# A change to a kernel

A Trainium2 kernel in raw Bass for eight cores. Each change is traced through the code before it is run; then its result is given, and at the end why.

## The inputs

The reference program's inputs, by name, type and shape, before any split over the cores:

~~~text
dense_ctx: float32 [1024, 16]
ids: int32 [1024, 32]
tbl_0: float32 [12500, 64]
tbl_1: float32 [125000, 64]
tbl_2: float32 [1250, 64]
tbl_3: float32 [125000, 64]
tbl_4: float32 [125000, 64]
tbl_5: float32 [1000, 64]
tbl_6: float32 [1250, 64]
tbl_7: float32 [1000, 64]
tbl_8: float32 [1250, 64]
tbl_9: float32 [1250, 64]
tbl_10: float32 [12500, 64]
tbl_11: float32 [1000, 64]
tbl_12: float32 [1000, 64]
tbl_13: float32 [1000, 64]
tbl_14: float32 [12500, 64]
tbl_15: float32 [1250, 64]
tbl_16: float32 [12500, 64]
tbl_17: float32 [1250, 64]
tbl_18: float32 [1250, 64]
tbl_19: float32 [1250, 64]
tbl_20: float32 [1250, 64]
tbl_21: float32 [12500, 64]
tbl_22: float32 [12500, 64]
tbl_23: float32 [1000, 64]
tbl_24: float32 [1000, 64]
tbl_25: float32 [12500, 64]
tbl_26: float32 [1000, 64]
tbl_27: float32 [1000, 64]
tbl_28: float32 [1000, 64]
tbl_29: float32 [1250, 64]
tbl_30: float32 [1250, 64]
tbl_31: float32 [1000, 64]
W_top1: float32 [208, 512]
b_top1: float32 [512]
W_top2: float32 [512, 256]
b_top2: float32 [256]
W_top3: float32 [256, 1]
L0_rec_w0: float32 [128, 1024]
L0_rec_b0: float32 [128]
L0_rec_w1: float32 [128, 2048]
L0_rec_b1: float32 [128]
~~~

## The kernel

This version passes the check below.

~~~python
from contextlib import ExitStack
import numpy as np
import concourse.bass as bass
from concourse import mybir
F32 = mybir.dt.float32
F32R = mybir.dt.float32r
I32 = mybir.dt.int32
ALU = mybir.AluOpType
ACT = mybir.ActivationFunctionType
AXIS = mybir.AxisListType
CORES = 8
P = 128
FIELDS = 32
DIM = 64
HID = 64
DIRECT = 64
OUT = HID + DIRECT
N = 512
SPT = N // DIM
HALF = FIELDS // 2
GATHERS = FIELDS * SPT // P
X_ROWS = 2 * FIELDS
GROUPS = P // FIELDS
RIGHTS = FIELDS // GROUPS
UNIT = RIGHTS // 2
LEFTS = HID // FIELDS
PLAIN = (0, 0)
SPLIT = ((0, UNIT), (1, 0), (1, UNIT))
NSPLIT = len(SPLIT)
FIRST = 1
OTHERS = slice(0, NSPLIT, 2)
LEFT0_STEP = 4
X_SLOTS = 3
OTHER_SLOTS = 2
STACK_SLOTS = 2
PAIR_TILES = 2
ALONE = 2 * PAIR_TILES
ALONE_EARLY = 2
SETS = ((2, 3, 4), (5, 6, 7))
SET_AT = (2, 8)
PAIR_ROWS = HALF * PAIR_TILES
STACK = 3 * PAIR_ROWS
EARLY_GATHERS = 12
EARLY_WRITES = 8
KIND_ALONE = UNIT
KIND_STACK = UNIT + 1
FIRST_KINDS = UNIT + 1
KINDS = FIRST_KINDS + PAIR_TILES
def build(nc, ids, table, w0_pairs, w0_stacks, w1_blocks, W_top1, W_top2, columns, dense, out):
    S = dense.shape[1]
    DENSE = dense.shape[0]
    TILES = S // SPT
    H1, H2 = W_top1.shape[1], W_top2.shape[1]
    M1, M2 = H1 // P, H2 // P
    LOW = DIRECT + DENSE
    assert FIELDS * 2 == HID == DIM and HALF * SPT == P and TILES % PAIR_TILES == 0
    assert M1 == 2 * LEFTS and M2 == 2 and LOW <= P and TILES > EARLY_GATHERS > EARLY_WRITES
    x_dram = nc.dram_tensor("x_rows", (TILES, X_ROWS, N), F32, kind="Internal").ap()
    with ExitStack() as ctx:
        def sb(name, shape, dt=F32):
            return ctx.enter_context(nc.sbuf_tensor(name, shape, dt))
        def ps(name, shape):
            return ctx.enter_context(nc.psum_tensor(name, shape, F32))
        def sem(name):
            return ctx.enter_context(nc.semaphore(name))
        id_base = sb("id_base", [P, GATHERS * TILES + GATHERS], I32)
        table_rows = sb("table_rows", [P, GATHERS * TILES], I32)
        rows = sb("rows", [P, TILES, GATHERS, DIM])
        xrot = sb("xrot", [P, X_SLOTS, RIGHTS, N])
        xoth = sb("xoth", [P, OTHER_SLOTS, N])
        xlow = sb("xlow", [P, N])
        xhigh = sb("xhigh", [P, N])
        z0 = sb("z0", [P, UNIT, N])
        za = sb("za", [P, 2, N])
        zq = sb("zq", [P, N])
        zqh = sb("zqh", [P, N], F32R)
        zql = sb("zql", [P, N], F32R)
        zps = sb("zps", [P, STACK_SLOTS, N], F32R)
        zp = sb("zp", [P, UNIT, N])
        z = sb("z", [P, NSPLIT, UNIT, N])
        zh = sb("zh", [P, NSPLIT, UNIT, N], F32R)
        zl = sb("zl", [P, NSPLIT, UNIT, N], F32R)
        sum_low = sb("sum_low", [P, S])
        sum_high = sb("sum_high", [P, S])
        w0 = sb("w0", [P, KINDS, OUT])
        wp = sb("wp", [P, PAIR_TILES, OUT], F32R)
        w1p = sb("w1p", [P, UNIT, OUT])
        w1h = sb("w1h", [P, NSPLIT, UNIT, OUT], F32R)
        w1l = sb("w1l", [P, NSPLIT, UNIT, OUT], F32R)
        cols = sb("cols", [P, columns.shape[1]])
        hA = sb("hA", [P, M1, S])
        hB = sb("hB", [P, M2, S])
        yrow = sb("yrow", [1, S])
        flat = z[:, :, :, :].rearrange("p i j n -> p i (j n)")
        w0_ab = flat[:, 1, 0:2 * FIRST_KINDS * OUT].rearrange("p (e k o) -> p e k o", e=2, k=FIRST_KINDS)
        w1s = flat[:, 2, 0:NSPLIT * UNIT * OUT].rearrange("p (i j o) -> p i j o", i=NSPLIT, j=UNIT)
        w0_st = hA[:, :, :].rearrange("p m s -> p (m s)").rearrange("p (e k o) -> p e k o", e=2, k=PAIR_TILES)
        flat_rows = rows[:, :, :, :].rearrange("p t g d -> p (t g d)")
        wA = flat_rows[:, 0:2 * H1].rearrange("p (k n) -> p k n", k=2)
        wB = flat_rows[:, 2 * H1:2 * H1 + M1 * H2].rearrange("p (m n) -> p m n", m=M1)
        bias0 = cols[:, 0:1]
        bias1 = cols[:, 1:2]
        biasA = cols[:, 2:2 + M1]
        biasB = cols[:, 2 + M1:2 + M1 + M2]
        wC = cols[:, 2 + M1 + M2:2 + M1 + 2 * M2]
        y0 = ps("y0", [P, N])
        other = ps("other", [P, N])
        y1 = ps("y1", [P, 2, N])
        topA = ps("topA", [P, 2 * LEFTS, N])
        left = topA[:, 0:LEFTS, :]
        ids_in = sem("ids_in")
        rows_known = sem("rows_known")
        gathered = [sem(f"gathered{t}") for t in range(TILES)]
        x_written = [sem(f"x_written{t}") for t in range(TILES)]
        w0_in = sem("w0_in")
        cols_in = sem("cols_in")
        w1_in = [sem(f"w1_in{i}") for i in range(2)]
        w1p_in = sem("w1p_in")
        top_in = sem("top_in")
        w0_stack_in = sem("w0_stack_in")
        w0_folded = sem("w0_folded")
        stack_folded = sem("stack_folded")
        wp_high = sem("wp_high")
        wp_low = sem("wp_low")
        w1_high = sem("w1_high")
        w1_low = sem("w1_low")
        x_start_in = [sem(f"x_start_in{h}") for h in range(2)]
        x_first_in = [sem(f"x_first_in{s}") for s in range(X_SLOTS)]
        x_second_in = [sem(f"x_second_in{s}") for s in range(X_SLOTS)]
        other_in = [sem(f"other_in{s}") for s in range(OTHER_SLOTS)]
        other_ready = sem("other_ready")
        alone_in = [sem(f"alone_in{t}") for t in range(ALONE)]
        alone_made = sem("alone_made")
        alone_late_made = sem("alone_late_made")
        set_in = sem("set_in")
        set_made = sem("set_made")
        set_high = sem("set_high")
        set_low = sem("set_low")
        stack_in = [sem(f"stack_in{s}") for s in range(STACK_SLOTS)]
        left_ready = [sem(f"left_ready{i}") for i in range(LEFTS)]
        z0_made = sem("z0_made")
        plain_made = sem("plain_made")
        z_made = [sem(f"z_made{i}") for i in range(NSPLIT)]
        z_high = [sem(f"z_high{i}") for i in range(NSPLIT)]
        z_low = [sem(f"z_low{i}") for i in range(NSPLIT)]
        l0_done = sem("l0_done")
        plain_done = sem("plain_done")
        high_done = [sem(f"high_done{i}") for i in range(NSPLIT)]
        low_done = [sem(f"low_done{i}") for i in range(NSPLIT)]
        direct_relu = sem("direct_relu")
        direct_summed = sem("direct_summed")
        last_relu = sem("last_relu")
        last_summed = sem("last_summed")
        hA_mm = sem("hA_mm")
        hA_ready = [sem(f"hA_ready{e}") for e in range(2)]
        hB_mm = sem("hB_mm")
        hB_ready = sem("hB_ready")
        y_mm = sem("y_mm")
        y_ready = sem("y_ready")
        y_out = sem("y_out")
        X_LOADS = GROUPS * 16
        OTHER_LOADS = GROUPS * 16
        STACK_LOADS = 3 * 16
        LEFT_PARTS = (2, 4)
        LOWER, UPPER = range(GROUPS // 2), range(GROUPS // 2, GROUPS)
        LAST = TILES - 1
        block = ctx.enter_context(nc.Block())
        def at_least(eng, s, value):
            if value > 0:
                eng.wait_ge(s, value)
        def view(ap, offset, dims):
            return bass.AP(ap.tensor, ap.offset + offset, [list(ap.ap[0])] + [list(d) for d in dims])
        def x_rows(t, row, dims):
            return bass.AP(x_dram.tensor, x_dram.offset + (t * X_ROWS + row) * N, [list(d) for d in dims])
        def set_pairs_before(k):
            return sum(len(s) for s in SETS[:k])
        def first_loads(t):
            return (t // X_SLOTS + (1 if t % X_SLOTS else 0)) * X_LOADS
        def second_loads(t):
            return (t // X_SLOTS + 1) * X_LOADS
        def load_x(eng, t, halves, groups=range(GROUPS)):
            s = t % X_SLOTS
            for h in halves:
                for g in groups:
                    src = x_rows(t, RIGHTS * g + UNIT * h, [[N, FIELDS], [1, UNIT * N]])
                    eng.dma_start(
                        xrot[FIELDS * g:FIELDS * (g + 1), s, UNIT * h:UNIT * (h + 1), :].rearrange("p j n -> p (j n)"),
                        src).then_inc((x_second_in if h else x_first_in)[s], 16)
        def load_start(eng, h, groups):
            n = UNIT // 2
            for g in groups:
                src = x_rows(0, RIGHTS * g + n * h, [[N, FIELDS], [1, n * N]])
                eng.dma_start(xrot[FIELDS * g:FIELDS * (g + 1), 0, n * h:n * (h + 1), :].rearrange("p j n -> p (j n)"),
                              src).then_inc(x_start_in[h], 16)
        def load_alone(eng, t):
            g = FIELDS * t
            for part, row in ((xlow, 0), (xhigh, HALF)):
                eng.dma_start(part[g:g + FIELDS, :],
                              x_rows(t, row, [[N, FIELDS], [1, N]])).then_inc(alone_in[t], 16)
        def write_x(eng, t, copy):
            dst = x_rows(t, copy * FIELDS, [[DIM, P], [HALF * N, GATHERS], [1, DIM]])
            eng.dma_start(dst, rows[:, t, :, :]).then_inc(x_written[t], 16)
        def load_other(eng, t, groups=range(GROUPS)):
            for g in groups:
                eng.dma_start(xoth[FIELDS * g:FIELDS * (g + 1), t % OTHER_SLOTS, :],
                              x_rows(t, LEFT0_STEP * g, [[N, FIELDS], [1, N]])).then_inc(other_in[t % OTHER_SLOTS], 16)
        @block.gpsimd
        def _(pool):
            pool.wait_ge(ids_in, 16)
            nc.gpsimd.tensor_tensor(
                table_rows[:].rearrange("p (t g) -> p t g", g=GATHERS),
                id_base[:, 0:GATHERS * TILES].rearrange("p (t g) -> p t g", g=GATHERS),
                view(id_base[:], GATHERS * TILES, [[0, TILES], [1, GATHERS]]),
                ALU.add).then_inc(rows_known, 1)
            pool.wait_ge(rows_known, 1)
            def gather(t, g):
                n = GATHERS * t + g
                pool.indirect_dma_start(
                    out=rows[:, t, g, :], out_offset=None, in_=table,
                    in_offset=bass.IndirectOffsetOnAxis(ap=table_rows[:, n:n + 1], axis=0),
                ).then_inc(gathered[t], 16)
            def low1(i, t):
                pool.wait_ge(z_high[i], t + 1)
                at_least(pool, low_done[i], t)
                nc.gpsimd.tensor_tensor(zl[:, i, :, :], z[:, i, :, :], zh[:, i, :, :].bitcast(F32),
                                        ALU.subtract).then_inc(z_low[i], 1)
            def products_alone_late():
                for t in range(ALONE):
                    pool.wait_ge(alone_in[t], 32)
                nc.gpsimd.tensor_tensor(za[:, 1, :], xlow[:], xhigh[:], ALU.mult).then_inc(alone_late_made, 1)
            def products_set(k):
                pool.wait_ge(set_in, 32 * set_pairs_before(k + 1))
                if k:
                    pool.wait_ge(set_high, k)
                    pool.wait_ge(set_low, k)
                mine = slice(0, PAIR_ROWS * len(SETS[k]))
                nc.gpsimd.tensor_tensor(zq[mine, :], xlow[mine, :], xhigh[mine, :], ALU.mult).then_inc(set_made, 1)
            def low_set(k):
                pool.wait_ge(set_high, k + 1)
                if k:
                    for s in range(STACK_SLOTS):
                        used = [n for n in range(SETS[0][0], SETS[k][0]) if n % STACK_SLOTS == s]
                        pool.wait_ge(stack_in[s], len(used) * STACK_LOADS)
                mine = slice(0, PAIR_ROWS * len(SETS[k]))
                nc.gpsimd.tensor_tensor(zql[mine, :], zq[mine, :], zqh[mine, :].bitcast(F32),
                                        ALU.subtract).then_inc(set_low, 1)
            for t in range(EARLY_GATHERS):
                for g in range(GATHERS):
                    gather(t, g)
            pool.wait_ge(alone_made, ALONE_EARLY)
            low1(FIRST, 0)
            gather(EARLY_GATHERS, 0)
            low1(0, 0)
            gather(EARLY_GATHERS, 1)
            products_alone_late()
            low1(2, 0)
            for t in range(1, TILES):
                if t in SET_AT:
                    products_set(SET_AT.index(t))
                low1(0, t)
                if t + EARLY_GATHERS < TILES:
                    gather(t + EARLY_GATHERS, 0)
                if t in SET_AT:
                    low_set(SET_AT.index(t))
                if t < LAST:
                    low1(1, t)
                if t + EARLY_GATHERS < TILES:
                    gather(t + EARLY_GATHERS, 1)
                if t < LAST:
                    low1(2, t)
        @block.sync
        def _(sp):
            sp.dma_start(id_base[:], ids).then_inc(ids_in, 16)
            def load_set(k):
                for m, n in enumerate(SETS[k]):
                    g = PAIR_ROWS * m
                    both = [[N, HALF], [X_ROWS * N, PAIR_TILES], [1, N]]
                    sp.dma_start(xlow[g:g + PAIR_ROWS, :], x_rows(PAIR_TILES * n, 0, both)).then_inc(set_in, 16)
                    sp.dma_start(xhigh[g:g + PAIR_ROWS, :], x_rows(PAIR_TILES * n, HALF, both)).then_inc(set_in, 16)
            def stack_pair(n):
                k = next(k for k, s in enumerate(SETS) if n in s)
                g = PAIR_ROWS * SETS[k].index(n)
                s = n % STACK_SLOTS
                sp.wait_ge(set_high, k + 1)
                sp.wait_ge(set_low, k + 1)
                if n > SETS[0][0] + 1:
                    sp.wait_ge(l0_done, PAIR_TILES * (n - 1))
                for part, source in enumerate((zqh, zqh, zql)):
                    sp.dma_start(zps[PAIR_ROWS * part:PAIR_ROWS * (part + 1), s, :].bitcast(F32),
                                 source[g:g + PAIR_ROWS, :].bitcast(F32)).then_inc(stack_in[s], 16)
            sp.wait_ge(gathered[0], 16 * GATHERS)
            write_x(sp, 0, 0)
            sp.wait_ge(x_written[0], 32)
            load_other(sp, 0, LOWER)
            load_start(sp, 0, LOWER)
            sp.wait_ge(gathered[1], 16 * GATHERS)
            for copy in range(2):
                write_x(sp, 1, copy)
            load_start(sp, 1, LOWER)
            load_alone(sp, 0)
            sp.wait_ge(x_written[1], 32)
            load_other(sp, 1, LOWER)
            load_x(sp, 1, [0], LOWER)
            load_alone(sp, 1)
            load_x(sp, 0, [1], LOWER)
            for t in range(2, 4):
                sp.wait_ge(gathered[t], 16 * GATHERS)
                for copy in range(2):
                    write_x(sp, t, copy)
            load_x(sp, 1, [1])
            sp.wait_ge(x_written[2], 32)
            sp.wait_ge(other_ready, 1)
            load_other(sp, 2)
            load_alone(sp, 2)
            sp.wait_ge(x_written[3], 32)
            load_alone(sp, 3)
            load_x(sp, 2, range(2))
            for t in range(4, EARLY_WRITES):
                sp.wait_ge(gathered[t], 16 * GATHERS)
                for copy in range(2):
                    write_x(sp, t, copy)
            for t in range(TILES):
                if t + EARLY_WRITES < TILES:
                    sp.wait_ge(gathered[t + EARLY_WRITES], 16 * GATHERS)
                    for copy in range(2):
                        write_x(sp, t + EARLY_WRITES, copy)
                if t + 1 in SET_AT:
                    k = SET_AT.index(t + 1)
                    for m in SETS[k]:
                        for u in range(PAIR_TILES * m, PAIR_TILES * (m + 1)):
                            sp.wait_ge(x_written[u], 32)
                    if k:
                        sp.wait_ge(set_made, k)
                    else:
                        sp.wait_ge(alone_made, ALONE_EARLY)
                        sp.wait_ge(alone_late_made, 1)
                    load_set(k)
                n = t // PAIR_TILES + 1
                if t % PAIR_TILES == 0 and ALONE <= PAIR_TILES * n < TILES:
                    stack_pair(n)
                if t + X_SLOTS < TILES:
                    u = t + X_SLOTS
                    sp.wait_ge(x_written[u], 32)
                    sp.wait_ge(other_ready, u - OTHER_SLOTS + 1)
                    load_other(sp, u)
                    sp.wait_ge(plain_made, 2 * (t + 1))
                    sp.wait_ge(z_made[1], t + 1)
                    load_x(sp, u, [0])
                    sp.wait_ge(z_made[0], t + 1)
                    sp.wait_ge(z_made[2], t + 1)
                    load_x(sp, u, [1])
                if t == TILES - X_SLOTS:
                    for u in range(TILES):
                        sp.wait_ge(x_written[u], 32)
                    sp.dma_start(sum_low[DIRECT:LOW, :], dense).then_inc(top_in, 16)
                    sp.dma_start(wA[0:LOW, 0, :], W_top1[0:LOW, :]).then_inc(top_in, 16)
                    sp.dma_start(wA[:, 1, :], W_top1[LOW:LOW + OUT, :]).then_inc(top_in, 16)
                    sp.dma_start(wB, W_top2.rearrange("(m p) n -> p m n", p=P)).then_inc(top_in, 16)
            sp.wait_ge(y_ready, 1)
            sp.dma_start(out.rearrange("b a -> a b"), yrow[0:1, :]).then_inc(y_out, 16)
            sp.wait_ge(y_out, 16)
        @block.scalar
        def _(act):
            def place_other(t):
                act.wait_ge(other_in[t % OTHER_SLOTS], (t // OTHER_SLOTS + 1) * OTHER_LOADS)
                at_least(act, z0_made, 2 * t)
                nc.scalar.activation(other[:], xoth[:, t % OTHER_SLOTS, :], ACT.Copy).then_inc(other_ready, 1)
            def hidden_out(t, i):
                act.wait_ge(l0_done, t + 1)
                if i == 0:
                    at_least(act, plain_made, 2 * t)
                    at_least(act, z_made[0], t)
                else:
                    at_least(act, z_made[1], t)
                    at_least(act, z_made[2], t)
                pieces = ((0, 0, HID), (HID, 0, HID)) if i == 0 else tuple(
                    (FIELDS * g, FIELDS * (1 - g % 2), FIELDS) for g in range(GROUPS))
                for dst, h, n in pieces:
                    nc.scalar.activation(left[dst:dst + n, i, :], y0[DIRECT + h:DIRECT + h + n, :], ACT.Relu,
                                         bias=bias0[DIRECT + h:DIRECT + h + n, :]).then_inc(left_ready[i], 1)
            def direct_out(t):
                act.wait_ge(l0_done, t + 1)
                nc.scalar.activation(y0[0:DIRECT, :], y0[0:DIRECT, :], ACT.Relu,
                                     bias=bias0[0:DIRECT, :]).then_inc(direct_relu, 1)
            def last_out(t):
                act.wait_ge(low_done[NSPLIT - 1], t + 1)
                nc.scalar.activation(y1[:, t % 2, :], y1[:, t % 2, :], ACT.Relu, bias=bias1).then_inc(last_relu, 1)
            def round1(i, t):
                act.wait_ge(z_made[i], t + 1)
                at_least(act, high_done[i], t)
                at_least(act, z_low[i], t)
                nc.scalar.activation(zh[:, i, :, :], z[:, i, :, :], ACT.Copy).then_inc(z_high[i], 1)
            def round_set(k):
                act.wait_ge(set_made, k + 1)
                if k:
                    for s in range(STACK_SLOTS):
                        used = [n for n in range(SETS[0][0], SETS[k][0]) if n % STACK_SLOTS == s]
                        act.wait_ge(stack_in[s], len(used) * STACK_LOADS)
                rows_of = slice(0, PAIR_ROWS * len(SETS[k]))
                nc.scalar.activation(zqh[rows_of, :], zq[rows_of, :], ACT.Copy).then_inc(set_high, 1)
            act.wait_ge(ids_in, 16)
            nc.scalar.activation(hB[:, 0, 0:1], id_base[:, 0:1].bitcast(F32), ACT.Copy)
            act.dma_start(w0_ab, w0_pairs).then_inc(w0_in, 16)
            act.wait_ge(gathered[0], 16 * GATHERS)
            write_x(act, 0, 1)
            act.dma_start(w1p[:], w1_blocks[:, 0, :, :]).then_inc(w1p_in, 16)
            act.dma_start(cols[:], columns).then_inc(cols_in, 16)
            act.wait_ge(x_written[0], 32)
            load_other(act, 0, UPPER)
            load_start(act, 0, UPPER)
            load_start(act, 1, UPPER)
            act.dma_start(w1s[:, FIRST, :, :], w1_blocks[:, 1 + FIRST, :, :]).then_inc(w1_in[0], 16)
            load_x(act, 0, [1], UPPER)
            place_other(0)
            act.wait_ge(x_written[1], 32)
            load_other(act, 1, UPPER)
            load_x(act, 1, [0], UPPER)
            act.dma_start(w1s[:, OTHERS, :, :], w1_blocks[:, 1 + OTHERS.start:1 + OTHERS.stop:OTHERS.step, :, :]).then_inc(w1_in[1], 16)
            act.dma_start(w0_st, w0_stacks).then_inc(w0_stack_in, 16)
            act.wait_ge(w1_in[0], 16)
            nc.scalar.activation(w1h[:, FIRST, :, :], w1s[:, FIRST, :, :], ACT.Copy).then_inc(w1_high, 1)
            place_other(1)
            act.wait_ge(cols_in, 16)
            hidden_out(0, 0)
            direct_out(0)
            hidden_out(0, 1)
            round1(FIRST, 0)
            act.wait_ge(w1_in[1], 16)
            nc.scalar.activation(w1h[:, OTHERS, :, :], w1s[:, OTHERS, :, :], ACT.Copy).then_inc(w1_high, 1)
            round1(0, 0)
            round1(2, 0)
            place_other(2)
            hidden_out(1, 0)
            direct_out(1)
            hidden_out(1, 1)
            act.wait_ge(stack_folded, 1)
            nc.scalar.activation(wp[0:STACK, :, :], w0[0:STACK, KIND_STACK:KINDS, :], ACT.Copy).then_inc(wp_high, 1)
            for t in range(1, TILES):
                round1(0, t)
                if t + 2 < TILES:
                    place_other(t + 2)
                if t in SET_AT:
                    round_set(SET_AT.index(t))
                round1(1, t)
                round1(2, t)
                if t + 1 < TILES:
                    hidden_out(t + 1, 0)
                    direct_out(t + 1)
                    hidden_out(t + 1, 1)
                last_out(t - 1)
            last_out(LAST)
            for m in range(0, M1, 2):
                act.wait_ge(hA_mm, m + 1)
                nc.scalar.activation(hA[:, m, :], topA[:, m, 0:S], ACT.Relu,
                                     bias=biasA[:, m:m + 1]).then_inc(hA_ready[0], 1)
            for m in range(M2):
                act.wait_ge(hB_mm, m + 1)
                nc.scalar.activation(hB[:, m, :], (y0 if m else other)[:, 0:S], ACT.Relu,
                                     bias=biasB[:, m:m + 1]).then_inc(hB_ready, 1)
            act.wait_ge(y_mm, 1)
            nc.scalar.activation(yrow[0:1, :], y1[0:1, 0, 0:S], ACT.Copy).then_inc(y_ready, 1)
        @block.vector
        def _(dve):
            def low_weights(units, n):
                dve.wait_ge(w1_high, n)
                nc.vector.tensor_tensor(w1l[:, units, :, :], w1s[:, units, :, :], w1h[:, units, :, :].bitcast(F32),
                                        ALU.subtract).then_inc(w1_low, 1)
            def low_stack():
                dve.wait_ge(wp_high, 1)
                mine = slice(PAIR_ROWS, 2 * PAIR_ROWS)
                nc.vector.tensor_tensor(wp[mine, :, :], w0[mine, KIND_STACK:KINDS, :], wp[mine, :, :].bitcast(F32),
                                        ALU.subtract).then_inc(wp_low, 1)
            def products_alone(t):
                dve.wait_ge(alone_in[t], 32)
                mine = slice(FIELDS * t, FIELDS * (t + 1))
                nc.vector.tensor_tensor(za[mine, 0, :], xlow[mine, :], xhigh[mine, :], ALU.mult).then_inc(alone_made, 1)
            def products0(t, halves=range(2)):
                s = t % X_SLOTS
                if t:
                    dve.wait_ge(x_first_in[s], first_loads(t))
                else:
                    dve.wait_ge(x_start_in[halves[0]], X_LOADS)
                dve.wait_ge(other_ready, t + 1)
                at_least(dve, l0_done, t)
                n = UNIT // 2 * len(halves)
                mine = slice(halves[0] * UNIT // 2, halves[0] * UNIT // 2 + n)
                nc.vector.tensor_tensor(z0[:, mine, :], view(other[:], 0, [[0, n], [1, N]]),
                                        xrot[:, s, mine, :], ALU.mult).then_inc(z0_made, len(halves))
            def operands(unit, t):
                i, first = unit
                s = t % X_SLOTS
                dve.wait_ge(left_ready[i], (t + 1) * LEFT_PARTS[i])
                if first:
                    dve.wait_ge(x_second_in[s], second_loads(t))
                elif t:
                    dve.wait_ge(x_first_in[s], first_loads(t))
                else:
                    for h in range(2):
                        dve.wait_ge(x_start_in[h], X_LOADS)
                return view(left[:, i, :], 0, [[0, UNIT], [1, N]]), xrot[:, s, first:first + UNIT, :]
            def products_plain(t, halves):
                n = UNIT // halves
                hidden, x = operands(PLAIN, t)
                at_least(dve, plain_done, t)
                for h in range(halves):
                    mine = slice(n * h, n * (h + 1))
                    nc.vector.tensor_tensor(zp[:, mine, :], hidden[:, mine, :], x[:, mine, :],
                                            ALU.mult).then_inc(plain_made, 2 // halves)
            def products1(i, t):
                hidden, x = operands(SPLIT[i], t)
                at_least(dve, z_low[i], t)
                nc.vector.tensor_tensor(z[:, i, :, :], hidden, x, ALU.mult).then_inc(z_made[i], 1)
            def low1(i, t):
                dve.wait_ge(z_high[i], t + 1)
                at_least(dve, low_done[i], t)
                nc.vector.tensor_tensor(zl[:, i, :, :], z[:, i, :, :], zh[:, i, :, :].bitcast(F32),
                                        ALU.subtract).then_inc(z_low[i], 1)
            def sum_direct(t):
                dve.wait_ge(direct_relu, t + 1)
                nc.vector.reduce_sum(sum_low[0:DIRECT, t * SPT:(t + 1) * SPT],
                                     y0[0:DIRECT, :].rearrange("p (a d) -> p a d", d=DIM),
                                     axis=AXIS.X).then_inc(direct_summed, 1)
            def sum_last(t):
                dve.wait_ge(last_relu, t + 1)
                nc.vector.reduce_sum(sum_high[:, t * SPT:(t + 1) * SPT],
                                     y1[:, t % 2, :].rearrange("p (a d) -> p a d", d=DIM),
                                     axis=AXIS.X).then_inc(last_summed, 1)
            dve.wait_ge(w0_in, 16)
            nc.vector.tensor_tensor(w0[:, 0:FIRST_KINDS, :], w0_ab[:, 0, :, :], w0_ab[:, 1, :, :], ALU.add).then_inc(w0_folded, 1)
            dve.wait_ge(w0_folded, 1)
            nc.vector.tensor_copy(w0[0:FIELDS, 0, :], w0_ab[0:FIELDS, 0, 0, :]).then_inc(w0_folded, 1)
            for half in range(2):
                products0(0, [half])
            products_alone(0)
            low_weights(FIRST, 1)
            products_plain(0, 2)
            products0(1)
            sum_direct(0)
            products1(FIRST, 0)
            products_alone(1)
            products1(0, 0)
            low_weights(OTHERS, 2)
            dve.wait_ge(w1_low, 2)
            products1(2, 0)
            dve.wait_ge(w0_stack_in, 16)
            nc.vector.tensor_tensor(w0[:, KIND_STACK:KINDS, :], w0_st[:, 0, :, :], w0_st[:, 1, :, :],
                                    ALU.add).then_inc(stack_folded, 1)
            low_stack()
            for t in range(1, TILES):
                if t + 1 < TILES:
                    products0(t + 1)
                sum_direct(t)
                products1(0, t)
                if t > 1:
                    sum_last(t - 2)
                products_plain(t, 1)
                products1(1, t)
                products1(2, t)
            sum_last(LAST - 1)
            low1(1, LAST)
            low1(2, LAST)
            sum_last(LAST)
            for m in range(1, M1, 2):
                dve.wait_ge(hA_mm, m + 1)
                nc.vector.tensor_scalar(hA[:, m, :], topA[:, m, 0:S], biasA[:, m:m + 1], 0.0, op0=ALU.add,
                                        op1=ALU.max).then_inc(hA_ready[1], 1)
        @block.tensor
        def _(pe):
            def layer0(t):
                if t:
                    for i in range(LEFTS):
                        pe.wait_ge(left_ready[i], t * LEFT_PARTS[i])
                    pe.wait_ge(direct_summed, t)
                for j in range(UNIT):
                    pe.wait_ge(z0_made, 2 * t + j * 2 // UNIT + 1)
                    nc.tensor.matmul(y0[:], w0[:, j, :], z0[:, j, :], start=(j == 0), stop=False)
                if t < ALONE:
                    late = t >= ALONE_EARLY
                    if late:
                        pe.wait_ge(alone_late_made, 1)
                    else:
                        pe.wait_ge(alone_made, t + 1)
                    mine = slice(FIELDS * t, FIELDS * t + HALF)
                    mm = nc.tensor.matmul(y0[:], w0[mine, KIND_ALONE, :], za[mine, 1 if late else 0, :],
                                          start=False, stop=True)
                else:
                    n = t // PAIR_TILES
                    s = n % STACK_SLOTS
                    pe.wait_ge(stack_in[s], len([m for m in range(SETS[0][0], n + 1) if m % STACK_SLOTS == s]) * STACK_LOADS)
                    mm = nc.tensor.matmul(y0[:], wp[0:STACK, t % PAIR_TILES, :], zps[0:STACK, s, :], start=False, stop=True)
                mm.then_inc(l0_done, 1)
            def layer1_plain(t):
                at_least(pe, last_summed, t - 1)
                for j in range(UNIT):
                    pe.wait_ge(plain_made, 2 * t + j * 2 // UNIT + 1)
                    mm = nc.tensor.matmul(y1[:, t % 2, :], w1p[:, j, :], zp[:, j, :], start=(j == 0), stop=False)
                mm.then_inc(plain_done, 1)
            def layer1_high(i, t):
                pe.wait_ge(z_high[i], t + 1)
                for j in range(UNIT):
                    for w in (w1h, w1l):
                        mm = nc.tensor.matmul(y1[:, t % 2, :], w[:, i, j, :], zh[:, i, j, :], start=False, stop=False)
                mm.then_inc(high_done[i], 1)
            def layer1_low(i, t):
                pe.wait_ge(z_low[i], t + 1)
                for j in range(UNIT):
                    mm = nc.tensor.matmul(y1[:, t % 2, :], w1h[:, i, j, :], zl[:, i, j, :], start=False,
                                          stop=(i == NSPLIT - 1 and j == UNIT - 1))
                mm.then_inc(low_done[i], 1)
            pe.wait_ge(w0_folded, 2)
            layer0(0)
            pe.wait_ge(w1p_in, 16)
            layer1_plain(0)
            layer0(1)
            pe.wait_ge(w1_low, 1)
            layer1_high(FIRST, 0)
            pe.wait_ge(w1_low, 2)
            layer1_high(0, 0)
            layer1_low(FIRST, 0)
            layer1_high(2, 0)
            layer1_low(0, 0)
            for t in range(1, TILES):
                if t + 1 == ALONE:
                    pe.wait_ge(wp_low, 1)
                if t + 1 < TILES:
                    layer0(t + 1)
                layer1_plain(t)
                layer1_low(2, t - 1)
                layer1_high(0, t)
                layer1_low(0, t)
                layer1_high(1, t)
                layer1_high(2, t)
                if t == LAST:
                    pe.wait_ge(top_in, 4 * 16)
                    pe.wait_ge(direct_summed, TILES)
                    pe.wait_ge(plain_made, 2 * TILES)
                    for i in range(NSPLIT):
                        pe.wait_ge(z_made[i], TILES)
                    for m in range(M1):
                        nc.tensor.matmul(topA[:, m, 0:S], wA[0:LOW, 0, m * P:(m + 1) * P], sum_low[0:LOW, :],
                                         start=True, stop=False)
                layer1_low(1, t)
            layer1_low(2, LAST)
            pe.wait_ge(last_summed, TILES)
            for m in range(M1):
                nc.tensor.matmul(topA[:, m, 0:S], wA[:, 1, m * P:(m + 1) * P], sum_high[:], start=False,
                                 stop=True).then_inc(hA_mm, 1)
            for a in range(M1):
                pe.wait_ge(hA_ready[a % 2], a // 2 + 1)
                for m in range(M2):
                    mm = nc.tensor.matmul((y0 if m else other)[:, 0:S], wB[:, a, m * P:(m + 1) * P], hA[:, a, :],
                                          start=(a == 0), stop=(a == M1 - 1))
                    if a == M1 - 1:
                        mm.then_inc(hB_mm, 1)
            for m in range(M2):
                pe.wait_ge(hB_ready, m + 1)
                mm = nc.tensor.matmul(y1[0:1, 0, 0:S], wC[:, m:m + 1], hB[:, m, :],
                                      start=(m == 0), stop=(m == M2 - 1))
            mm.then_inc(y_mm, 1)
def pair_fields():
    g, q = (a.reshape(P, 1) for a in np.unravel_index(np.arange(P), (GROUPS, FIELDS)))
    j = np.arange(UNIT).reshape(1, UNIT)
    left = np.broadcast_to((LEFT0_STEP * g + q) % FIELDS, (P, UNIT))
    right = (RIGHTS * g + j + q) % FIELDS
    r, tile = (a.reshape(P, 1) for a in np.unravel_index(np.arange(P) % PAIR_ROWS, (HALF, PAIR_TILES)))
    mine = (tile == np.arange(PAIR_TILES).reshape(1, PAIR_TILES)) & (np.arange(P).reshape(P, 1) < STACK)
    alone = q < HALF
    left = np.concatenate([left, np.where(alone, q, FIELDS), np.where(mine, r, FIELDS)], axis=1)
    right = np.concatenate([right, np.where(alone, q + HALF, FIELDS), np.where(mine, r + HALF, FIELDS)], axis=1)
    return left, right
def kernel(**inputs):
    import concourse.bacc as bacc
    from concourse.bass_utils import run_bass_kernel_spmd
    a = {name: np.asarray(value) for name, value in inputs.items()}
    ids, dense = a["ids"], a["dense_ctx"]
    B = ids.shape[0]
    S = B // CORES
    TILES = S // SPT
    tables = [a[f"tbl_{f}"] for f in range(FIELDS)]
    table = np.concatenate(tables, axis=0)
    starts = np.cumsum([0] + [t.shape[0] for t in tables[:-1]]).astype(np.int32)
    base = np.repeat(starts.reshape(GATHERS, HALF), SPT, axis=1).T
    def direct_first(w):
        return np.concatenate([w[HID:], w[:HID]], axis=0)
    w0 = direct_first(a["L0_rec_w0"]).reshape(OUT, FIELDS, FIELDS)
    w0 = np.pad(w0, ((0, 0), (0, 1), (0, 1))).transpose(1, 2, 0)
    left, right = pair_fields()
    both = np.stack([w0[left, right], w0[right, left]], axis=1)
    w0_pairs = np.ascontiguousarray(both[:, :, :FIRST_KINDS])
    w0_stacks = np.ascontiguousarray(both[:, :, FIRST_KINDS:])
    w1 = a["L0_rec_w1"].reshape(OUT, HID, FIELDS).transpose(1, 2, 0)
    g, q = (v.reshape(P, 1) for v in np.unravel_index(np.arange(P), (GROUPS, FIELDS)))
    j = np.arange(UNIT).reshape(1, UNIT)
    units = [w1[FIELDS * ((g + i) % LEFTS) + q, (RIGHTS * g + first + j + q) % FIELDS] for i, first in (PLAIN,) + SPLIT]
    w1_blocks = np.ascontiguousarray(np.stack(units, axis=1))
    W1 = a["W_top1"]
    W_top1 = np.concatenate([W1[:DIRECT], W1[DIRECT + OUT:], W1[DIRECT:DIRECT + OUT]], axis=0)
    W_top2 = np.ascontiguousarray(a["W_top2"])
    columns = np.concatenate([direct_first(a["L0_rec_b0"]).reshape(P, 1), a["L0_rec_b1"].reshape(P, 1),
                              a["b_top1"].reshape(-1, P).T, a["b_top2"].reshape(-1, P).T,
                              a["W_top3"].reshape(-1, P).T], axis=1)
    columns = np.ascontiguousarray(columns)
    maps = []
    for core in range(CORES):
        mine = slice(core * S, (core + 1) * S)
        by_row = ids[mine].reshape(TILES, SPT, GATHERS, HALF).transpose(3, 1, 0, 2).reshape(P, TILES * GATHERS)
        maps.append({"in_ids": np.ascontiguousarray(np.concatenate([by_row, base], axis=1)),
                     "in_table": table, "in_w0": w0_pairs, "in_w0_stacks": w0_stacks, "in_w1": w1_blocks, "in_W_top1": W_top1,
                     "in_W_top2": W_top2, "in_columns": columns,
                     "in_dense": np.ascontiguousarray(dense[mine].T)})
    nc = bacc.Bacc("TRN2", target_bir_lowering=False)
    aps = {name: nc.dram_tensor(name, v.shape, mybir.dt.from_np(v.dtype), kind="ExternalInput").ap()
           for name, v in maps[0].items()}
    out = nc.dram_tensor("out_y", (S, 1), F32, kind="ExternalOutput").ap()
    build(nc, aps["in_ids"], aps["in_table"], aps["in_w0"], aps["in_w0_stacks"], aps["in_w1"], aps["in_W_top1"], aps["in_W_top2"],
          aps["in_columns"], aps["in_dense"], out)
    r = run_bass_kernel_spmd(nc, maps, core_ids=list(range(CORES)))
    return np.concatenate([r.results[core]["out_y"] for core in range(CORES)], axis=0)
~~~

## The check

Each version is built for the chip and then run in the instruction-level simulator with its race detector on. The run must end, and the outputs must be finite and agree with the reference within bounds. A version can fail by a data race, a semaphore race, a deadlock, NaN or inf, wrong values, a read of memory that it has not written, or a refusal by the build. The simulator fills memory that was never written with NaN and refuses most reads of bytes that still belong to an earlier tile. The race detector takes semaphore waits and drains, with what follows from them, as order. Queue order serves between TensorE's matmuls and transposes, except in the row-tile case below; on another engine it does not order a compute instruction's write after an earlier compute instruction's read, whatever the distance. It also counts as data races, when nothing orders them, two engines on one PSUM bank and 32-partition quadrant, reads included; two matmuls from different row tiles of one tiling mode into one bank and quadrant; and two Pool instructions in which different Q7 cores both read or both write the same 16 partitions, the cores being counted from each operand's start partition. A wait on an engine's compute instruction covers its earlier compute instructions. Most reads of SBUF or PSUM bytes last written under another tensor's name are refused, padding included.

## Change 1, to the kernel above

~~~diff
--- before.py
+++ after.py
@@ -46,7 +46,7 @@
 KIND_STACK = UNIT + 1
 FIRST_KINDS = UNIT + 1
 KINDS = FIRST_KINDS + PAIR_TILES
-def build(nc, ids, table, w0_pairs, w0_stacks, w1_blocks, W_top1, W_top2, columns, dense, out):
+def build(nc, ids, table, spreads, w0_pairs, w0_stacks, w1_blocks, W_top1, W_top2, columns, dense, out):
     S = dense.shape[1]
     DENSE = dense.shape[0]
     TILES = S // SPT
@@ -68,6 +68,8 @@
         rows = sb("rows", [P, TILES, GATHERS, DIM])
         xrot = sb("xrot", [P, X_SLOTS, RIGHTS, N])
         xoth = sb("xoth", [P, OTHER_SLOTS, N])
+        x32 = sb("x32", [FIELDS, N])
+        turns = sb("turns", [FIELDS, 1 + UNIT, P])
         xlow = sb("xlow", [P, N])
         xhigh = sb("xhigh", [P, N])
         z0 = sb("z0", [P, UNIT, N])
@@ -108,6 +110,7 @@
         y1 = ps("y1", [P, 2, N])
         topA = ps("topA", [P, 2 * LEFTS, N])
         left = topA[:, 0:LEFTS, :]
+        spread = [y1[:, 0, :], y1[:, 1, :]] + [topA[:, LEFTS + m, :] for m in range(2)]
         ids_in = sem("ids_in")
         rows_known = sem("rows_known")
         gathered = [sem(f"gathered{t}") for t in range(TILES)]
@@ -124,7 +127,10 @@
         wp_low = sem("wp_low")
         w1_high = sem("w1_high")
         w1_low = sem("w1_low")
-        x_start_in = [sem(f"x_start_in{h}") for h in range(2)]
+        spreads_in = sem("spreads_in")
+        x32_in = sem("x32_in")
+        x_spread = sem("x_spread")
+        x_copied = sem("x_copied")
         x_first_in = [sem(f"x_first_in{s}") for s in range(X_SLOTS)]
         x_second_in = [sem(f"x_second_in{s}") for s in range(X_SLOTS)]
         other_in = [sem(f"other_in{s}") for s in range(OTHER_SLOTS)]
@@ -186,12 +192,11 @@
                     eng.dma_start(
                         xrot[FIELDS * g:FIELDS * (g + 1), s, UNIT * h:UNIT * (h + 1), :].rearrange("p j n -> p (j n)"),
                         src).then_inc((x_second_in if h else x_first_in)[s], 16)
-        def load_start(eng, h, groups):
-            n = UNIT // 2
-            for g in groups:
-                src = x_rows(0, RIGHTS * g + n * h, [[N, FIELDS], [1, n * N]])
-                eng.dma_start(xrot[FIELDS * g:FIELDS * (g + 1), 0, n * h:n * (h + 1), :].rearrange("p j n -> p (j n)"),
-                              src).then_inc(x_start_in[h], 16)
+        def load_x32(eng, g):
+            mine = slice(HALF * g, HALF * (g + 1))
+            eng.dma_start(x32[mine, :].rearrange("f (s d) -> f s d", d=DIM), rows[:, 0, g, :]).then_inc(x32_in, 16)
+        def other_loads(t):
+            return (t // OTHER_SLOTS + t % OTHER_SLOTS) * OTHER_LOADS
         def load_alone(eng, t):
             g = FIELDS * t
             for part, row in ((xlow, 0), (xhigh, HALF)):
@@ -289,27 +294,25 @@
                     sp.dma_start(zps[PAIR_ROWS * part:PAIR_ROWS * (part + 1), s, :].bitcast(F32),
                                  source[g:g + PAIR_ROWS, :].bitcast(F32)).then_inc(stack_in[s], 16)
             sp.wait_ge(gathered[0], 16 * GATHERS)
-            write_x(sp, 0, 0)
-            sp.wait_ge(x_written[0], 32)
-            load_other(sp, 0, LOWER)
-            load_start(sp, 0, LOWER)
+            load_x32(sp, 0)
+            for copy in range(2):
+                write_x(sp, 0, copy)
             sp.wait_ge(gathered[1], 16 * GATHERS)
             for copy in range(2):
                 write_x(sp, 1, copy)
-            load_start(sp, 1, LOWER)
+            sp.wait_ge(x_written[0], 32)
             load_alone(sp, 0)
+            load_x(sp, 0, [1])
             sp.wait_ge(x_written[1], 32)
-            load_other(sp, 1, LOWER)
-            load_x(sp, 1, [0], LOWER)
+            load_other(sp, 1)
             load_alone(sp, 1)
-            load_x(sp, 0, [1], LOWER)
+            load_x(sp, 1, [0])
             for t in range(2, 4):
                 sp.wait_ge(gathered[t], 16 * GATHERS)
                 for copy in range(2):
                     write_x(sp, t, copy)
             load_x(sp, 1, [1])
             sp.wait_ge(x_written[2], 32)
-            sp.wait_ge(other_ready, 1)
             load_other(sp, 2)
             load_alone(sp, 2)
             sp.wait_ge(x_written[3], 32)
@@ -362,8 +365,8 @@
         @block.scalar
         def _(act):
             def place_other(t):
-                act.wait_ge(other_in[t % OTHER_SLOTS], (t // OTHER_SLOTS + 1) * OTHER_LOADS)
-                at_least(act, z0_made, 2 * t)
+                act.wait_ge(other_in[t % OTHER_SLOTS], other_loads(t))
+                act.wait_ge(z0_made, UNIT * t)
                 nc.scalar.activation(other[:], xoth[:, t % OTHER_SLOTS, :], ACT.Copy).then_inc(other_ready, 1)
             def hidden_out(t, i):
                 act.wait_ge(l0_done, t + 1)
@@ -398,43 +401,38 @@
                         act.wait_ge(stack_in[s], len(used) * STACK_LOADS)
                 rows_of = slice(0, PAIR_ROWS * len(SETS[k]))
                 nc.scalar.activation(zqh[rows_of, :], zq[rows_of, :], ACT.Copy).then_inc(set_high, 1)
+            act.dma_start(turns[:], spreads).then_inc(spreads_in, 16)
             act.wait_ge(ids_in, 16)
             nc.scalar.activation(hB[:, 0, 0:1], id_base[:, 0:1].bitcast(F32), ACT.Copy)
             act.dma_start(w0_ab, w0_pairs).then_inc(w0_in, 16)
             act.wait_ge(gathered[0], 16 * GATHERS)
-            write_x(act, 0, 1)
+            load_x32(act, 1)
             act.dma_start(w1p[:], w1_blocks[:, 0, :, :]).then_inc(w1p_in, 16)
             act.dma_start(cols[:], columns).then_inc(cols_in, 16)
-            act.wait_ge(x_written[0], 32)
-            load_other(act, 0, UPPER)
-            load_start(act, 0, UPPER)
-            load_start(act, 1, UPPER)
             act.dma_start(w1s[:, FIRST, :, :], w1_blocks[:, 1 + FIRST, :, :]).then_inc(w1_in[0], 16)
-            load_x(act, 0, [1], UPPER)
-            place_other(0)
-            act.wait_ge(x_written[1], 32)
-            load_other(act, 1, UPPER)
-            load_x(act, 1, [0], UPPER)
+            act.dma_start(w0_st, w0_stacks).then_inc(w0_stack_in, 16)
             act.dma_start(w1s[:, OTHERS, :, :], w1_blocks[:, 1 + OTHERS.start:1 + OTHERS.stop:OTHERS.step, :, :]).then_inc(w1_in[1], 16)
-            act.dma_start(w0_st, w0_stacks).then_inc(w0_stack_in, 16)
+            for j in range(UNIT):
+                act.wait_ge(x_spread, j + 1)
+                nc.scalar.activation(xrot[:, 0, j, :], spread[j], ACT.Copy).then_inc(x_copied, 1)
             act.wait_ge(w1_in[0], 16)
             nc.scalar.activation(w1h[:, FIRST, :, :], w1s[:, FIRST, :, :], ACT.Copy).then_inc(w1_high, 1)
-            place_other(1)
+            act.wait_ge(stack_folded, 1)
+            nc.scalar.activation(wp[0:STACK, :, :], w0[0:STACK, KIND_STACK:KINDS, :], ACT.Copy).then_inc(wp_high, 1)
+            act.wait_ge(w1_in[1], 16)
+            nc.scalar.activation(w1h[:, OTHERS, :, :], w1s[:, OTHERS, :, :], ACT.Copy).then_inc(w1_high, 1)
             act.wait_ge(cols_in, 16)
             hidden_out(0, 0)
+            place_other(1)
             direct_out(0)
             hidden_out(0, 1)
             round1(FIRST, 0)
-            act.wait_ge(w1_in[1], 16)
-            nc.scalar.activation(w1h[:, OTHERS, :, :], w1s[:, OTHERS, :, :], ACT.Copy).then_inc(w1_high, 1)
             round1(0, 0)
+            place_other(2)
             round1(2, 0)
-            place_other(2)
             hidden_out(1, 0)
             direct_out(1)
             hidden_out(1, 1)
-            act.wait_ge(stack_folded, 1)
-            nc.scalar.activation(wp[0:STACK, :, :], w0[0:STACK, KIND_STACK:KINDS, :], ACT.Copy).then_inc(wp_high, 1)
             for t in range(1, TILES):
                 round1(0, t)
                 if t + 2 < TILES:
@@ -474,18 +472,18 @@
                 dve.wait_ge(alone_in[t], 32)
                 mine = slice(FIELDS * t, FIELDS * (t + 1))
                 nc.vector.tensor_tensor(za[mine, 0, :], xlow[mine, :], xhigh[mine, :], ALU.mult).then_inc(alone_made, 1)
-            def products0(t, halves=range(2)):
+            def products0_start():
+                dve.wait_ge(other_ready, 1)
+                for j in range(UNIT):
+                    dve.wait_ge(x_copied, j + 1)
+                    nc.vector.tensor_tensor(z0[:, j, :], other[:], xrot[:, 0, j, :], ALU.mult).then_inc(z0_made, 1)
+            def products0(t):
                 s = t % X_SLOTS
-                if t:
-                    dve.wait_ge(x_first_in[s], first_loads(t))
-                else:
-                    dve.wait_ge(x_start_in[halves[0]], X_LOADS)
+                dve.wait_ge(x_first_in[s], first_loads(t))
                 dve.wait_ge(other_ready, t + 1)
-                at_least(dve, l0_done, t)
-                n = UNIT // 2 * len(halves)
-                mine = slice(halves[0] * UNIT // 2, halves[0] * UNIT // 2 + n)
-                nc.vector.tensor_tensor(z0[:, mine, :], view(other[:], 0, [[0, n], [1, N]]),
-                                        xrot[:, s, mine, :], ALU.mult).then_inc(z0_made, len(halves))
+                dve.wait_ge(l0_done, t)
+                nc.vector.tensor_tensor(z0[:], view(other[:], 0, [[0, UNIT], [1, N]]), xrot[:, s, 0:UNIT, :],
+                                        ALU.mult).then_inc(z0_made, UNIT)
             def operands(unit, t):
                 i, first = unit
                 s = t % X_SLOTS
@@ -495,8 +493,7 @@
                 elif t:
                     dve.wait_ge(x_first_in[s], first_loads(t))
                 else:
-                    for h in range(2):
-                        dve.wait_ge(x_start_in[h], X_LOADS)
+                    dve.wait_ge(x_copied, UNIT)
                 return view(left[:, i, :], 0, [[0, UNIT], [1, N]]), xrot[:, s, first:first + UNIT, :]
             def products_plain(t, halves):
                 n = UNIT // halves
@@ -529,23 +526,22 @@
             nc.vector.tensor_tensor(w0[:, 0:FIRST_KINDS, :], w0_ab[:, 0, :, :], w0_ab[:, 1, :, :], ALU.add).then_inc(w0_folded, 1)
             dve.wait_ge(w0_folded, 1)
             nc.vector.tensor_copy(w0[0:FIELDS, 0, :], w0_ab[0:FIELDS, 0, 0, :]).then_inc(w0_folded, 1)
-            for half in range(2):
-                products0(0, [half])
+            products0_start()
             products_alone(0)
             low_weights(FIRST, 1)
-            products_plain(0, 2)
-            products0(1)
-            sum_direct(0)
-            products1(FIRST, 0)
-            products_alone(1)
-            products1(0, 0)
-            low_weights(OTHERS, 2)
-            dve.wait_ge(w1_low, 2)
-            products1(2, 0)
             dve.wait_ge(w0_stack_in, 16)
             nc.vector.tensor_tensor(w0[:, KIND_STACK:KINDS, :], w0_st[:, 0, :, :], w0_st[:, 1, :, :],
                                     ALU.add).then_inc(stack_folded, 1)
             low_stack()
+            low_weights(OTHERS, 2)
+            products_plain(0, 2)
+            products0(1)
+            products_alone(1)
+            sum_direct(0)
+            products1(FIRST, 0)
+            products1(0, 0)
+            dve.wait_ge(w1_low, 2)
+            products1(2, 0)
             for t in range(1, TILES):
                 if t + 1 < TILES:
                     products0(t + 1)
@@ -572,7 +568,7 @@
                         pe.wait_ge(left_ready[i], t * LEFT_PARTS[i])
                     pe.wait_ge(direct_summed, t)
                 for j in range(UNIT):
-                    pe.wait_ge(z0_made, 2 * t + j * 2 // UNIT + 1)
+                    pe.wait_ge(z0_made, UNIT * t + j + 1)
                     nc.tensor.matmul(y0[:], w0[:, j, :], z0[:, j, :], start=(j == 0), stop=False)
                 if t < ALONE:
                     late = t >= ALONE_EARLY
@@ -607,6 +603,15 @@
                     mm = nc.tensor.matmul(y1[:, t % 2, :], w1h[:, i, j, :], zl[:, i, j, :], start=False,
                                           stop=(i == NSPLIT - 1 and j == UNIT - 1))
                 mm.then_inc(low_done[i], 1)
+            def spread_x():
+                nc.tensor.matmul(other[:], turns[:, 0, :], x32[:],
+                                 start=True, stop=True).then_inc(other_ready, 1)
+                for j in range(UNIT):
+                    nc.tensor.matmul(spread[j], turns[:, 1 + j, :], x32[:],
+                                     start=True, stop=True).then_inc(x_spread, 1)
+            pe.wait_ge(spreads_in, 16)
+            pe.wait_ge(x32_in, GATHERS * 16)
+            spread_x()
             pe.wait_ge(w0_folded, 2)
             layer0(0)
             pe.wait_ge(w1p_in, 16)
@@ -693,6 +698,9 @@
     j = np.arange(UNIT).reshape(1, UNIT)
     units = [w1[FIELDS * ((g + i) % LEFTS) + q, (RIGHTS * g + first + j + q) % FIELDS] for i, first in (PLAIN,) + SPLIT]
     w1_blocks = np.ascontiguousarray(np.stack(units, axis=1))
+    m = np.arange(P)
+    turned = [(LEFT0_STEP * (m // FIELDS) + m) % FIELDS] + [(RIGHTS * (m // FIELDS) + k + m) % FIELDS for k in range(UNIT)]
+    spreads = np.stack([np.arange(FIELDS).reshape(FIELDS, 1) == f for f in turned], axis=1).astype(np.float32)
     W1 = a["W_top1"]
     W_top1 = np.concatenate([W1[:DIRECT], W1[DIRECT + OUT:], W1[DIRECT:DIRECT + OUT]], axis=0)
     W_top2 = np.ascontiguousarray(a["W_top2"])
@@ -705,14 +713,14 @@
         mine = slice(core * S, (core + 1) * S)
         by_row = ids[mine].reshape(TILES, SPT, GATHERS, HALF).transpose(3, 1, 0, 2).reshape(P, TILES * GATHERS)
         maps.append({"in_ids": np.ascontiguousarray(np.concatenate([by_row, base], axis=1)),
-                     "in_table": table, "in_w0": w0_pairs, "in_w0_stacks": w0_stacks, "in_w1": w1_blocks, "in_W_top1": W_top1,
+                     "in_table": table, "in_spreads": spreads, "in_w0": w0_pairs, "in_w0_stacks": w0_stacks, "in_w1": w1_blocks, "in_W_top1": W_top1,
                      "in_W_top2": W_top2, "in_columns": columns,
                      "in_dense": np.ascontiguousarray(dense[mine].T)})
     nc = bacc.Bacc("TRN2", target_bir_lowering=False)
     aps = {name: nc.dram_tensor(name, v.shape, mybir.dt.from_np(v.dtype), kind="ExternalInput").ap()
            for name, v in maps[0].items()}
     out = nc.dram_tensor("out_y", (S, 1), F32, kind="ExternalOutput").ap()
-    build(nc, aps["in_ids"], aps["in_table"], aps["in_w0"], aps["in_w0_stacks"], aps["in_w1"], aps["in_W_top1"], aps["in_W_top2"],
+    build(nc, aps["in_ids"], aps["in_table"], aps["in_spreads"], aps["in_w0"], aps["in_w0_stacks"], aps["in_w1"], aps["in_W_top1"], aps["in_W_top2"],
           aps["in_columns"], aps["in_dense"], out)
     r = run_bass_kernel_spmd(nc, maps, core_ids=list(range(CORES)))
     return np.concatenate([r.results[core]["out_y"] for core in range(CORES)], axis=0)
~~~

### Trace

1. Hunks in order.
 - `build` gains `spreads`. SBUF gains `x32` [32,512] and `turns` [32,5,128].
 - `spread` names four PSUM banks: `y1` 0 and 1, `topA` 2 and 3.
 - `x_start_in` goes; `spreads_in`, `x32_in`, `x_spread`, `x_copied` come.
 - `load_start` goes; `load_x32` and `other_loads` come.
 - SP writes both copies of tile 0 and takes over all early loads; its `other_ready` 1 wait before `load_other(sp, 2)` goes.
 - `place_other` has new counts. ACT copies `spread` into `xrot[:, 0, 0:4]`, and its weight rounding moves.
 - DVE gets `products0_start`, `products0` increments by `UNIT`, and its prologue is reordered.
 - PE gets `spread_x` and new `z0_made` counts. The host builds `spreads`.

2. Constants: FIELDS 32, GROUPS 4, RIGHTS 8, UNIT 4, LEFTS 2. The `w0_st` view makes M1·S = 512, and M1 = 4, so S = 128 and TILES = 16.
 PSUM: `y0` 1, `other` 1, `y1` 2, `topA` 4, eight banks, no new one.
 SBUF grows by 2048 + 2560 = 4608 bytes a partition. The old tensors sum to 193840 bytes, so about 198448 against about 212,800 usable. There is room.

3. Does `x32` hold the right data? `by_row` transposes to (HALF, SPT, ...), so partition p = 8f + s. `load_x32` reads `rows[:, 0, g, :]`, 128 runs of 64, and writes `x32[16g:16g+16]` as (16, 8, 64). Flattened, run 8f + s lands at field 16g + f, columns 64s on. Both sides have 8192 elements. The shapes differ, but each side keeps its partitions in dim 0, as the Trainium skill's DMA page requires; partition steps do not appear in later dims. `load_set` already pairs [32,512] with [16,2,512], so unequal shapes build. Both issuers wait `gathered[0]` at 32. PE waits `x32_in` at 32, the full sum of both DMAs, so all 32 rows are written.

4. Is the selection right? `turns` comes from np.stack of five (32,128) arrays on axis 1: (32,5,128). Column m of matrix 0 picks field (4g + q) mod 32, which is what `load_other` placed with `LEFT0_STEP * g` and 32 rows. Matrix 1+j picks (8g + j + q) mod 32, what the removed `load_start` gave at slot j. The matmul computes lhsT.T @ rhs, [32,128] with [32,512], so each output is a copied row. Operands are plain F32, one-hot, so nothing is rounded to F32R. The host names `m` and `k` do not overwrite `g`, `q` or `left` for a later use.

5. PSUM conflicts in `spread_x`: five matmuls write five different banks, all with partitions 0–31 as K, so row tile 0. ACT reads `spread[j]` after `x_spread` j+1, while PE writes other banks. `layer1_plain(0)` overwrites `y1[:, 0]`: can it pass ACT's read? It waits `plain_made`, whose DVE producer ran `dve.wait_ge(x_copied, UNIT)` in `operands`. This also puts the full-row matmul behind the K=32 one by semaphores, not only queue order. `y1[:, 1]` comes later still, and `topA` 2 and 3 wait for `plain_made` 32. No gap.

6. `other`: PE writes it and increments `other_ready` to 1; DVE waits 1 and reads four times. `place_other(1)` by ACT waits `z0_made` 4, so after all four reads, and raises `other_ready` to 2. Could two engines' increments meet one wait? ACT's increment follows DVE's wait on PE's, so no. `place_other(2)` waits 8, met by `products0(1)`; the last, t = 15, waits 60.

7. `other_loads`: t=1 gives 64 on slot 1, t=2 gives 64 on slot 0, t=3 128 on slot 1, t=4 128 on slot 0, t=15 512 on slot 1. Tile 0 no longer uses slot 0, so slot 0's first load is tile 2, and the dropped `other_ready` wait guarded nothing. `load_other(3)` waits 2 (tile 1 placed), `load_other(4)` waits 3.

8. `z0_made`: 1,2,3,4 and then steps of 4. `layer0(t)` waits 4t + j + 1: tile 0 gets 1–4, tile 1 gets 5–8 after a jump to 8, tile 15 gets 61–64. `products0(t)` waits `l0_done` t before rewriting `z0`, and PE there had waited for the old writes.

9. `xrot` slot 0. ACT writes 0:4, DMA writes 4:8 with `load_x(sp, 0, [1])`, four DMAs, 64 = `second_loads(0)`. First half of tile 3: `first_loads(3)` = 64, no tile-0 DMA counted. `load_x(sp, 3, [0])` waits `plain_made` 2 and `z_made[1]` 1, which cover ACT's writes and DVE's reads including `products0_start`. Tile 1's first half is one 64 on slot 1, `first_loads(1)` = 64. SP waits `x_written[0]` and `x_written[1]` before reading those rows.

10. Deadlock, the prologue by engine.
 - PE: `spreads_in`, `x32_in`, spread, `w0_folded` 2, `layer0(0)` needing `z0_made` and `alone_made` 1.
 - ACT: four copies, `w1h` FIRST, then waits `stack_folded`.
 - DVE: start products, `products_alone(0)` (SP data only), `low_weights(FIRST, 1)`, fold the stack, then `low_stack` waits `wp_high`, which ACT gives right after `stack_folded`. `low_weights(OTHERS, 2)` waits `w1_high` 2, ACT's next instruction.
 - ACT then goes to `hidden_out(0, 0)` on `l0_done` 1, and `place_other(1)` on SP data and `z0_made` 4.
 - DVE: `products_plain`, `products0(1)` on `other_ready` 2, `products_alone(1)`, `sum_direct(0)`. PE's `layer0(1)` needs the last three of these and `left_ready`.
 - ACT's `round1(0, 0)` then `place_other(2)` and `round1(2, 0)` need only earlier DVE products and SP's tile 2 load, which sits behind early gathers. Pool's `alone_made` 2 is reached. No cycle.

11. Aliases after the reorder. `w0_ab` lies in `z[:, 1]`; `products1(FIRST, 0)` writes it after `left_ready`, hence `l0_done`, hence PE's `w0_folded` 2. `w1s` lies in `z[:, 2]`; `dve.wait_ge(w1_low, 2)` still precedes `products1(2, 0)`, and ACT's reads are behind `w1_high` 2. `w0_st` in `hA` is read long before the top layer writes it. All these are same-name bytes.

12. `rows` is overwritten by `wA` and `wB` near the end. The new readers, the `load_x32` DMAs, are not in `x_written`. SP had waited `plain_made`, behind `x_copied`, `x_spread` and PE's `x32_in` 32. That orders them.

13. Remaining names: every use of `x_start_in` and `load_start` is replaced; LOWER and UPPER are merely unused. ACT reading PSUM into F32 SBUF is legal, and each `products0_start` has one PSUM input. `x_copied`'s wait orders DVE after ACT.

14. Nothing found fails. The riskiest new access is PE's reuse of `y1[:, 0]` after the spread, closed by `dve.wait_ge(x_copied, UNIT)` ahead of `plain_made`. A small doubt stays on the unequal DMA shapes of `load_x32`. The forecast is a pass.

Verdict before the run: it passes the check (chance of passing: 88 in 100).

### Result

The version passed the check.

## Why change 1 passed

A near version failed with a data race:

~~~text
PsumBankConflict: PSUM bank conflict (core 0): Activation READ(y1) and the earlier DVE READ(y1) both use PSUM bank 2, partitions 0-31, and nothing orders them: the earlier instruction is DVE instruction #3 and engine Activation is only synchronized with DVE instructions through #0.
Prior Instruction I-1252 : DVE TensorTensor wait:S[x_spread]>=2 out=[dt.float32@z0_set:[[2048, 128], [1, 512]]] in=[dt.float32@xoth_set:[[1024, 128], [1, 512]], dt.float32@y1_set:[[1024, 128], [1, 512]]] op=AluOpType.mult  update:S[z0_made]++1
[cut]
~~~

From that version to this one:

~~~diff
--- before.py
+++ after.py
@@ -314,5 +314,4 @@
             load_x(sp, 1, [1])
             sp.wait_ge(x_written[2], 32)
-            sp.wait_ge(z0_made, UNIT)
             load_other(sp, 2)
             load_alone(sp, 2)
@@ -414,8 +413,6 @@
             act.dma_start(w0_st, w0_stacks).then_inc(w0_stack_in, 16)
             act.dma_start(w1s[:, OTHERS, :, :], w1_blocks[:, 1 + OTHERS.start:1 + OTHERS.stop:OTHERS.step, :, :]).then_inc(w1_in[1], 16)
-            act.wait_ge(x_spread, 1)
-            nc.scalar.activation(xoth[:, 0, :], other[:], ACT.Copy).then_inc(other_ready, 1)
             for j in range(UNIT):
-                act.wait_ge(x_spread, j + 2)
+                act.wait_ge(x_spread, j + 1)
                 nc.scalar.activation(xrot[:, 0, j, :], spread[j], ACT.Copy).then_inc(x_copied, 1)
             act.wait_ge(w1_in[0], 16)
@@ -479,6 +476,6 @@
                 dve.wait_ge(other_ready, 1)
                 for j in range(UNIT):
-                    dve.wait_ge(x_spread, j + 2)
-                    nc.vector.tensor_tensor(z0[:, j, :], xoth[:, 0, :], spread[j], ALU.mult).then_inc(z0_made, 1)
+                    dve.wait_ge(x_copied, j + 1)
+                    nc.vector.tensor_tensor(z0[:, j, :], other[:], xrot[:, 0, j, :], ALU.mult).then_inc(z0_made, 1)
             def products0(t):
                 s = t % X_SLOTS
@@ -609,5 +606,5 @@
             def spread_x():
                 nc.tensor.matmul(other[:], turns[:, 0, :], x32[:],
-                                 start=True, stop=True).then_inc(x_spread, 1)
+                                 start=True, stop=True).then_inc(other_ready, 1)
                 for j in range(UNIT):
                     nc.tensor.matmul(spread[j], turns[:, 1 + j, :], x32[:],
~~~

The easiest place to break is the start of tile 0, where the field rows now arrive in PSUM and both ACT and DVE need them. In the passing version only ACT reads the `spread` banks at that point, through `nc.scalar.activation(xrot[:, 0, j, :], spread[j], ACT.Copy)`. DVE multiplies `other[:]` with the SBUF copy `xrot[:, 0, j, :]`, after `dve.wait_ge(x_copied, j + 1)`.

The near version had DVE read `spread[j]` itself after `x_spread` j + 2, and ACT copied the same `spread[j]` after the same count. Both waits look back to PE, so neither engine waited for the other's read of `spread[j]`; DVE's `other_ready` wait covered only ACT's earlier copy of `other[:]`. The message names that pair: the DVE TensorTensor with `x_spread` >= 2, so j = 0, and an Activation read of `y1` on bank 2, partitions 0-31.

The rule is in the check's text and in the Trainium skill's PSUM page: two engines may not be on one bank and quadrant together, reads included. The page records ScalarE-read against VectorE-read as a collision measured on trn2.

`other` is safe too: PE's `other_ready` orders DVE's reads, and `place_other(1)` writes it only after `z0_made` 4. PE's reuse of `y1[:, 0]` follows `plain_made`, whose producer waited `x_copied` 4.

The trace in hindsight. The forecast was right. Step 5 with step 13 decided it: ACT reads `spread[j]`, and "`x_copied`'s wait orders DVE after ACT". The trace never asked outright whether ACT and DVE read one bank together, the near version's fault, so its reasons cover that risk only by implication.

Step 1 is false in "takes over all early loads": ACT still issues `load_x32(act, 1)` and the weight loads. Nothing rests on it.

The counts hold on recount: 193840 + 4608 = 198448 bytes, `other_loads` 64, 64, 128, 128 and 512, `z0_made` up to 64. The pass settles, for this check, the doubt about the unequal shapes in `load_x32`; a chip was not run.

To carry over. When a change puts data in PSUM that two engines then use, check for each bank and 32-partition quadrant that every pair of accesses by different engines, two reads included, is ordered between those engines and not merely after the same PE write.
